# A change to a kernel

A Trainium2 kernel in raw Bass. Each change is traced through the code before it is run; then its result is given, and at the end why.

## The inputs

From the reference program:

~~~python
kernel_name = 'mk_prb_d1_jaxref_r8_b47a8b'
~~~

The reference program's inputs, by name, type and shape:

~~~text
L0_attn_query: float32 [2, 512, 256]
L0_attn_w_q: float32 [256, 2048]
L0_attn_b_q: float32 [2048]
L0_attn_w_k: float32 [256, 2048]
L0_attn_b_k: float32 [2048]
L0_attn_w_v: float32 [256, 2048]
L0_attn_b_v: float32 [2048]
L0_attn_w_o: float32 [2048, 256]
L0_attn_b_o: float32 [256]
L0_ffn_gate_w: float32 [60, 256]
L0_ffn_shared_gate_w: float32 [1, 256]
L0_ffn_w13: float32 [60, 352, 256]
L0_ffn_w2: float32 [60, 256, 176]
L0_ffn_se_gate_up_w: float32 [1408, 256]
L0_ffn_se_down_w: float32 [256, 704]
~~~

## The kernel

This version passes the check below. Parts that the changes do not touch are left out, as marked.

~~~python
from contextlib import ExitStack
# ... lines 2 to 7 stand in the diff
ALU = mybir.AluOpType
ACT = mybir.ActivationFunctionType
AX = mybir.AxisListType
P = 128
BATCH, SEQ, D = 2, 512, 256
TOK = BATCH * SEQ
TT = TOK // P
QT = SEQ // P
HC = D // P
NH, HD = 16, 128
UNITS = BATCH * NH
E, TOPK, I = 60, 4, 176
IH = I // 2
SHARED = 4
SCALE = float(HD) ** -0.5
MASKED = -1e10
# ... lines 24 to 33 stand in the diff
    with ExitStack() as ctx:
        def sb(name, shape, dt=F32):
            return ctx.enter_context(nc.sbuf_tensor(name, shape, dt))
        def sem(name):
            return ctx.enter_context(nc.semaphore(name))
        x_slots = nc.dram_tensor("x_slots", [TILES * P, D], F32)
        y_slots = nc.dram_tensor("y_slots", [TILES * P, D], F32)
        banks = [ctx.enter_context(nc.psum_tensor(f"bank{k}", [P, 512], F32)) for k in range(8)]
# ... lines 42 to 111 stand in the diff
        y_st = [sem(f"y_st{k}") for k in range(RING)]
# ... lines 113 to 122 stand in the diff
            sem("rt_" + n) for n in ("shift", "exp", "chosen", "ntile", "owner"))
        count_ps, start_ps, owner_ps = sem("count_ps"), sem("start_ps"), sem("owner_ps")
        slots_rdy, owners_rdy, sgate_rdy = sem("slots_rdy"), sem("owners_rdy"), sem("sgate_rdy")
        s_h, s_sil, s_hid, s_hTp, s_hT, s_y, s_acc = (
            sem("s_" + n) for n in ("h", "sil", "hid", "hTp", "hT", "y", "acc"))
# ... lines 128 to 137 stand in the diff
        def _(sp):
# ... lines 139 to 147 stand in the diff
                if due(i - RING + 1):
                    sp.wait_ge(e_xTp, i - RING + 1)
                if due(i - RING + 1):
                    sp.wait_ge(e_h, i - RING + 1)
                if due(i - RING + 1):
                    sp.wait_ge(e_y, i - RING + 1)
                e = sp.value_load(owners[0:1, bass.ds(i, 1)], min_val=0, max_val=E - 1)
                sp.dma_start(x_t[:, k, :], x_slots[bass.ds(i * P, P), :]).then_inc(ld_tile[k], 16)
                sp.dma_start(wup[:, k, :], w_up[bass.ds(e, 1)].rearrange("s p n -> p (s n)")).then_inc(ld_tile[k], 16)
                sp.dma_start(wdn[:, k, :], w_down[bass.ds(e, 1)].rearrange("s p n -> p (s n)")).then_inc(ld_tile[k], 16)
            for i in range(RING):
                load_tile(i, i)
            with sp.Fori(1, TILES // RING) as n:
                for k in range(RING):
                    load_tile(n * RING + k, k)
            for i in range(TILES // RING * RING, TILES):
# ... lines 164 to 182 stand in the diff
            for t in range(TT):
                sp.wait_ge(total, t + 1)
                sp.dma_start(out[t * P:(t + 1) * P, :], acc[:, t, :]).then_inc(out_st, 16)
            sp.wait_ge(out_st, 16 * TT)
        def combine(pool, n):
            t, j = divmod(n, TOPK)
            weight = top[:, t, j:j + 1]
            sums_before = (TOPK - 1) * t + max(j - 1, 0)
            pool.wait_ge(fetched[n % 4], 16 * (n // 4 + 1))
            if due(sums_before):
                pool.wait_ge(summed, sums_before)
            into = moe[:, t, :] if j == 0 else part[:, :]
            pool.tensor_scalar(into, got[:, n % 4, :], weight, None, ALU.mult).then_inc(scaled, 1)
            if j:
                pool.wait_ge(scaled, n + 1)
                pool.tensor_tensor(moe[:, t, :], moe[:, t, :], part[:, :], ALU.add).then_inc(summed, 1)
        @block.gpsimd
        def _(pool):
            pool.memset(zeros[:, :], 0.0).then_inc(const0, 1)
            pool.memset(ident[:, :], 0.0).then_inc(const1, 1)
            pool.memset(identb[:, :], 0.0).then_inc(const1, 1)
            pool.memset(maskb[:, :], 0.0).then_inc(const1, 1)
            pool.memset(earlier[:, :], 1.0).then_inc(const1, 1)
            pool.memset(upto[:, :], 1.0).then_inc(const1, 1)
            pool.memset(onesb[:, :], 1.0).then_inc(const1, 1)
            pool.wait_ge(const1, 6)
            for m in (ident, identb):
                pool.affine_select(out=m[:, :], in_=m[:, :], compare_op=ALU.not_equal, fill=1.0,
                                   base=0, pattern=[[-1, P]], channel_multiplier=1).then_inc(const2, 1)
            pool.affine_select(out=maskb[:, :], in_=maskb[:, :], compare_op=ALU.is_ge, fill=MASKED / SCALE,
                               base=0, pattern=[[-1, P]], channel_multiplier=1).then_inc(const2, 1)
            pool.affine_select(out=earlier[:, :], in_=earlier[:, :], compare_op=ALU.is_ge, fill=0.0,
                               base=-1, pattern=[[1, P]], channel_multiplier=-1).then_inc(const2, 1)
            pool.affine_select(out=upto[:, :], in_=upto[:, :], compare_op=ALU.is_ge, fill=0.0,
# ... lines 217 to 244 stand in the diff
            for n in range(2 * HC):
                c, g = n % HC, n // HC
                for m in range(4):
                    t = 4 * g + m
                    pe.wait_ge(xn_rdy, t + 1)
                    ins = pe.transpose(banks[n][:, m * P:(m + 1) * P], xn[:, t, c * P:(c + 1) * P], ident[:, :])
                ins.then_inc(xnT_ps, 1)
            pe.wait_ge(xnT_rdy, 4)
            pe.wait_ge(ld_gates, 16)
            for t in range(TT):
                for c in range(HC):
# ... lines 256 to 261 stand in the diff
                    pe.matmul(banks[5][:, t * E:(t + 1) * E], (earlier if s == t else onesb)[:, :],
                              chosen[:, s, :], start=s == 0, stop=s == t)
# ... lines 264 to 269 stand in the diff
            pe.wait_ge(rt_owner, 1)
            pe.matmul(banks[6][0:1, 0:P], ownerb[:, :], identb[:, :], start=True, stop=True).then_inc(owner_ps, 1)
            pe.wait_ge(ld_shared, 32)
            last = SHARED * TT - 1
            def s_step(k, q, t):
# ... lines 275 to 308 left out
            pe.wait_ge(s_acc, last + 1)
            def e_step(i, j):
# ... lines 311 to 330 left out
                if not static or 0 <= i + 2 < TILES:
                    k, b = (j + 2) % RING, j % 2
                    if static:
                        pe.wait_ge(ld_tile[k], 48 * ((i + 2) // RING + 1))
                    else:
                        pe.wait_ge(ld_tile[k], 48 * (1 + (j + 2) // RING) + (i - j) * (48 // RING))
# ... lines 337 to 341 left out
                if not static or 0 <= i - 1 < TILES:
# ... lines 343 to 345 left out
                    if due(i - 2):
                        pe.wait_ge(e_yc, i - 2)
                    for c in range(2):
                        ins = pe.matmul(banks[6 + b][:, 0:D], hT[:, b, c * P:(c + 1) * P],
                                        wdn[:, k, c * D:(c + 1) * D], start=c == 0, stop=c == 1)
# ... lines 351 to 405 stand in the diff
                                               prob[:, P_AT[q] + k * P:P_AT[q] + (k + 1) * P], ident[:, :])
                            at += P
                    ins.then_inc(a_tp, 1)
# ... lines 409 to 415 stand in the diff
                    elif h == 0:
                        pe.wait_ge(a_vs, u + 3 + g)
                    else:
# ... lines 419 to 437 stand in the diff
                    project(u + 1, (j + 1) % 4, n + (j == 3))
                if exists(u, UNITS):
                    transposes(u)
                if exists(u - 1, UNITS):
                    output(u - 1, (j - 1) % 4, n - (j == 0))
                if exists(u + 1, UNITS):
                    scores(u + 1)
                if exists(u, UNITS):
                    weigh(u, j)
            run_units(pe, a_step)
        @block.scalar
# ... lines 449 to 463 stand in the diff
            act.activation(sgate[:, :], logits[:, :, E:E + 1].rearrange("p t a -> p (t a)"), ACT.Exp,
                           scale=-1.0).then_inc(sg_exp, 1)
            def s_step(k, t):
                if exists(k + 1, SHARED * TT):
                    b = (t + 1) % 2
# ... lines 469 to 471 left out
                    act.activation(sil[:, b, :], banks[b][:, 0:I], ACT.Silu).then_inc(s_sil, 1)
                if exists(k, SHARED * TT):
# ... lines 474 to 477 left out
                    act.activation(hT[:, b, :], banks[2 + b][0:IH, 0:2 * P], ACT.Copy).then_inc(s_hT, 1)
            run_shared(act, lambda k, q, t: s_step(k, t))
            def e_step(i, j):
                if exists(i + 1, TILES):
# ... lines 482 to 485 left out
                    act.activation(sil[:, b, :], banks[b][:, 0:I], ACT.Silu).then_inc(e_sil, 1)
                if exists(i, TILES):
# ... lines 488 to 491 left out
                    act.activation(hT[:, b, :], banks[2 + b][0:IH, 0:2 * P], ACT.Copy).then_inc(e_hT, 1)
                if exists(i - 2, TILES):
                    k = (j - 2) % RING
                    if due(i - 1):
                        act.wait_ge(e_yc, i - 1)
                    act.dma_start(y_slots[bass.ds((i - 2) * P, P), :], y_sb[:, k, :]).then_inc(y_st[k], 16)
# ... lines 498 to 532 stand in the diff
            chain = [0]
            def link(ins):
                chain[0] += 1
                ins.then_inc(dve_chain, 1)
                dve.wait_ge(dve_chain, chain[0])
# ... lines 538 to 544 left out
            dve.tensor_scalar(vareps[:, :], mv[:, :, 1], EPS, None, ALU.add).then_inc(var_rdy, 1)
            dve.wait_ge(root_rdy, 1)
            link(dve.reciprocal(rstd[:, :], root[:, :]))
            link(dve.tensor_tensor(root[:, :], rstd[:, :], rstd[:, :], ALU.mult))
            link(dve.tensor_tensor(root[:, :], root[:, :], vareps[:, :], ALU.mult))
            link(dve.tensor_scalar(root[:, :], root[:, :], -0.5, 1.5, ALU.mult, ALU.add))
            link(dve.tensor_tensor(rstd[:, :], rstd[:, :], root[:, :], ALU.mult))
            for t in range(TT):
# ... lines 553 to 560 stand in the diff
            dve.wait_ge(const2, 7)
            link(dve.tensor_reduce(lmax[:, :], logits, AX.X, ALU.max))
            dve.tensor_tensor(shifted[:, :, :], logits, lmax[:, :, None].to_broadcast(over), ALU.subtract).then_inc(rt_shift, 1)
            dve.wait_ge(rt_exp, 1)
            link(dve.tensor_reduce(psum_e[:, :], probs[:, :, :], AX.X, ALU.add))
# ... lines 566 to 574 left out
            for j in range(TOPK):
                ins = dve.tensor_tensor(onehot[:, j], iota_e[:, None, :].to_broadcast(over),
                                        topf[:, :, j:j + 1].to_broadcast(over), ALU.is_equal)
            link(ins)
            for j in range(2):
# ... lines 580 to 585 stand in the diff
            dve.tensor_scalar(ntileb[:, :], ntile[:, :], ROUND, None, ALU.subtract).then_inc(rt_ntile, 1)
            dve.wait_ge(start_ps, 1)
            link(dve.tensor_scalar(ends[:, :], banks[7][:, 64:64 + E], iota_p[:, 0:1], None, ALU.is_le))
            link(dve.tensor_reduce(owner[:, :], ends[:, :], AX.X, ALU.add))
            dve.tensor_scalar(ownerb[:, :], owner[:, :], float(E - 1), None, ALU.min).then_inc(rt_owner, 1)
# ... lines 591 to 596 left out
            dve.tensor_copy(slot[:, :, :], slotf[:, :, :]).then_inc(slots_rdy, 1)
            dve.wait_ge(owner_ps, 1)
            dve.tensor_copy(owners[:, :], banks[6][0:1, 0:P]).then_inc(owners_rdy, 1)
            dve.wait_ge(sg_exp, 1)
            link(dve.tensor_scalar(sgate[:, :], sgate[:, :], 1.0, None, ALU.add))
            dve.reciprocal(sgate[:, :], sgate[:, :]).then_inc(sgate_rdy, 1)
            dve.wait_ge(sgate_rdy, 1)
            dve.wait_ge(acc_init, 1)
            def s_step(k, t):
                if exists(k + 1, SHARED * TT):
# ... lines 607 to 610 left out
                    dve.tensor_tensor(hid[:, b, :], sil[:, b, :], banks[b][:, I:2 * I], ALU.mult).then_inc(s_hid, 1)
                if exists(k - 1, SHARED * TT):
# ... lines 613 to 617 left out
                    dve.scalar_tensor_tensor(out=acc[:, t0, :], in0=banks[6 + b][:, 0:D], scalar=sgate[:, t0:t0 + 1],
                                             in1=acc[:, t0, :], op0=ALU.mult, op1=ALU.add).then_inc(s_acc, 1)
            run_shared(dve, lambda k, q, t: s_step(k, t))
            def e_step(i, j):
                if exists(i + 1, TILES):
# ... lines 623 to 626 left out
                    dve.tensor_tensor(hid[:, b, :], sil[:, b, :], banks[b][:, I:2 * I], ALU.mult).then_inc(e_hid, 1)
                if exists(i + 2, TILES):
# ... lines 629 to 632 left out
                    dve.tensor_copy(xT[:, b, :], banks[4 + b][:, 0:HC * P]).then_inc(e_xT, 1)
                if exists(i - 1, TILES):
                    b, k = (j - 1) % 2, (j - 1) % RING
                    if due(i):
                        dve.wait_ge(e_y, i)
                    if isinstance(i, int):
                        if due(16 * ((i - 1) // RING)):
                            dve.wait_ge(y_st[k], 16 * ((i - 1) // RING))
                    else:
# ... lines 642 to 678 stand in the diff
                        for m in range(2):
                            q = 2 * g + m
                            to = acc[:, (j0 // 2) * QT + q, :]
                            ins = dve.scalar_tensor_tensor(out=to, in0=banks[6 + g][:, m * D:(m + 1) * D],
                                                           scalar=rsum[:, j0 % 2, q:q + 1], in1=to,
                                                           op0=ALU.mult, op1=ALU.add)
# ... lines 685 to 696 stand in the diff
            for t in range(TT):
                dve.tensor_tensor(acc[:, t, :], acc[:, t, :], moe[:, t, :], ALU.add).then_inc(total, 1)
def exists(index, count):
    return not isinstance(index, int) or 0 <= index < count
# ... lines 701 to 727 left out
def kernel(L0_attn_query, L0_attn_w_q, L0_attn_b_q, L0_attn_w_k, L0_attn_b_k, L0_attn_w_v, L0_attn_b_v,
# ... lines 729 to 738 left out
    w_qk = f(np.concatenate([by_head(L0_attn_w_q).reshape(NH, P, HC * HD), by_head(L0_attn_w_k).reshape(NH, P, HC * HD),
                             column(L0_attn_b_q), column(L0_attn_b_k)], axis=2))
    w_v = f(np.asarray(L0_attn_w_v).reshape(HC, P, NH // 2, 2 * HD).transpose(2, 1, 0, 3).reshape(NH // 2, P, HC * 2 * HD))
    w_o = f(np.asarray(L0_attn_w_o).reshape(NH, HD, D))
    gate_up = np.asarray(L0_ffn_se_gate_up_w).reshape(2, SHARED, I, D).transpose(1, 0, 2, 3).reshape(SHARED, 2 * I, D)
    down = np.asarray(L0_ffn_se_down_w).reshape(D, SHARED, I).transpose(1, 0, 2)
    up_all = np.concatenate([np.asarray(L0_ffn_w13), gate_up])
    down_all = np.concatenate([np.asarray(L0_ffn_w2), down])
    w_up = f(up_all.transpose(0, 2, 1).reshape(E + SHARED, HC, P, 2 * I).transpose(0, 2, 1, 3).reshape(E + SHARED, P, HC * 2 * I))
    w_down = f(down_all.transpose(0, 2, 1).reshape(E + SHARED, 2, IH, D).transpose(0, 2, 1, 3).reshape(E + SHARED, IH, 2 * D))
# ... lines 749 to 755 stand in the diff
    args = [nc.dram_tensor(name, a.shape, mybir.dt.from_np(a.dtype), kind="ExternalInput").ap() for name, a in arrays.items()]
    out = nc.dram_tensor("out", (TOK, D), F32, kind="ExternalOutput").ap()
    layer_kernel(nc, *args, out)
    r = run_bass_kernel_spmd(nc, [arrays], core_ids=[0])
    return r.results[0]["out"].reshape(BATCH, SEQ, D)
~~~

## The check

Each version is built for the chip and then run in the instruction-level simulator with its race detector on. The run must end, and the outputs must be finite and agree with the reference within bounds. A version can fail by a data race, a semaphore race, a deadlock, NaN or inf, wrong values, a read of memory that it has not written, or a refusal by the build. The simulator fills memory that was never written with NaN and refuses most reads of bytes that still belong to an earlier tile.

## Change 1, to the kernel above

~~~diff
--- before.py
+++ after.py
@@ -2,6 +2,7 @@
 import concourse.bass as bass
 from concourse import mybir
 F32 = mybir.dt.float32
+F32R = mybir.dt.float32r
 BF16 = mybir.dt.bfloat16
 I32 = mybir.dt.int32
 U32 = mybir.dt.uint32
@@ -24,10 +25,17 @@
 EPS = 1e-5
 TILES = (TOK * TOPK + E * (P - 1)) // P
 RING = 8
+ZERO_PARTS = 16
 ROUND = 1.5 * 2 ** 23
-P_AT = {0: 0, 2: 128, 1: 512, 3: 768}
-PT_AT = {0: 0, 1: 512, 3: 896, 2: 1024}
-PCOLS = 1280
+P_AT = (0, P, 3 * P, 6 * P)
+PCOLS = 10 * P
+PT_AT = {0: 0, 3: 4 * P, 1: 6 * P, 2: 9 * P}
+PT_COLS = 11 * P
+PT_FROM = (0, P, 2 * P, 2 * P)
+SCORES = ((0, 0, 0, 2 * P), (1, 0, 2 * P, 2 * P), (2, 1, 0, 3 * P), (3, 2, 0, 4 * P))
+TRANSPOSED = ((3, 0, PT_AT[0], 4 * P), (4, 0, PT_AT[3] + P, 4 * P), (1, 0, PT_AT[2], 2 * P))
+PASSES = ((1, 0), (0, 1), (0, 0))
+HI, LO = 0, 1
 def due(count):
     return not isinstance(count, int) or count > 0
 def layer_kernel(nc, x, w_qk, w_v, w_o, b_v, b_o, gates, w_up, w_down, out):
@@ -42,70 +50,83 @@
         ident = sb("ident", [P, P])
         identb = sb("identb", [P, P], BF16)
         maskb = sb("maskb", [P, P], BF16)
-        earlier = sb("earlier", [P, P], BF16)
-        upto = sb("upto", [P, P], BF16)
-        onesb = sb("onesb", [P, P], BF16)
-        iota_e = sb("iota_e", [P, E])
-        iota_p = sb("iota_p", [P, 1])
-        zeros = sb("zeros", [P, TILES * D // 8])
-        x_sb = sb("x_sb", [P, TT, D])
-        xn = sb("xn", [P, TT, D])
-        xnT = sb("xnT", [P, HC, TOK])
         acc = sb("acc", [P, TT, D])
         moe = sb("moe", [P, TT, D])
-        bo_sb = sb("bo_sb", [P, D])
-        bv_sb = sb("bv_sb", [P, NH * HD])
-        stats = sb("stats", [P, TT, 6])
-        mv = sb("mv", [P, TT, 2])
-        rstd = sb("rstd", [P, TT])
-        vareps = sb("vareps", [P, TT])
-        root = sb("root", [P, TT])
-        gates_sb = sb("gates_sb", [P, HC, E + 1])
-        lmax = sb("lmax", [P, TT])
-        shifted = sb("shifted", [P, TT, E])
-        probs = sb("probs", [P, TT, E])
-        psum_e = sb("psum_e", [P, TT])
+        xnT_r = sb("xnT_r", [P, 2, HC, TOK], F32R)
         top = sb("top", [P, TT, 8])
-        topi = sb("topi", [P, TT, 8], U32)
-        topf = sb("topf", [P, TT, 8])
-        onehot = sb("onehot", [P, TOPK, TT, E])
-        pair = sb("pair", [P, 2, TT, E])
-        chosen = sb("chosen", [P, TT, E], BF16)
-        ntile = sb("ntile", [E, P])
-        ntileb = sb("ntileb", [E, P], BF16)
-        ends = sb("ends", [P, E])
-        base = sb("base", [P, E])
-        place = sb("place", [P, TT, E])
-        slotf = sb("slotf", [P, TOPK, TT])
         slot = sb("slot", [P, TOPK, TT], I32)
-        owner = sb("owner", [P, 1])
-        ownerb = sb("ownerb", [P, 1], BF16)
-        owners = sb("owners", [1, P], I32)
-        sgate = sb("sgate", [P, TT])
-        wup_sh = sb("wup_sh", [P, SHARED, HC * 2 * I])
-        wdn_sh = sb("wdn_sh", [IH, SHARED, 2 * D])
-        x_t = sb("x_t", [P, RING, D])
-        wup = sb("wup", [P, RING, HC * 2 * I])
-        wdn = sb("wdn", [IH, RING, 2 * D])
-        xT = sb("xT", [P, 2, HC * P])
-        sil = sb("sil", [P, 2, I])
-        hid = sb("hid", [P, 2, I])
-        hT = sb("hT", [IH, 2, 2 * P])
         y_sb = sb("y_sb", [P, RING, D])
         got = sb("got", [P, 4, D])
         part = sb("part", [P, D])
-        wqk_sb = sb("wqk_sb", [P, 2, 2 * HC * HD + 2])
-        wv_sb = sb("wv_sb", [P, HC * 2 * HD])
-        wo_sb = sb("wo_sb", [P, 2, D])
-        qT = sb("qT", [P, SEQ])
-        kT = sb("kT", [P, SEQ])
-        v_sb = sb("v_sb", [P, 2, QT, 2 * HD])
-        prob = sb("prob", [P, PCOLS])
-        probT = sb("probT", [P, PCOLS])
-        oT = sb("oT", [P, SEQ])
+        wqk_in = sb("wqk_in", [P, 2, 2 * HC * HD + 2])
+        wv_in = sb("wv_in", [P, HC * 2 * HD])
+        wo_in = sb("wo_in", [P, 2, D])
+        bias_qk = sb("bias_qk", [P, 2, 2])
+        wqk_r = sb("wqk_r", [P, 2, 2, 2 * HC * HD], F32R)
+        wv_r = sb("wv_r", [P, 2, HC * 2 * HD], F32R)
+        wo_r = sb("wo_r", [P, 2, 2, D], F32R)
         nmax = sb("nmax", [P, 2, QT])
+        nmaxs = sb("nmaxs", [P, 2, QT])
         sums = sb("sums", [P, 2, QT])
         rsum = sb("rsum", [P, 2, QT])
+        early = ExitStack()
+        def sb1(name, shape, dt=F32):
+            return early.enter_context(nc.sbuf_tensor(name, shape, dt))
+        earlier = sb1("earlier", [P, P], BF16)
+        upto = sb1("upto", [P, P], BF16)
+        onesb = sb1("onesb", [P, P], BF16)
+        iota_e = sb1("iota_e", [P, E])
+        iota_p = sb1("iota_p", [P, 1])
+        zeros = sb1("zeros", [P, TILES * D // ZERO_PARTS])
+        x_sb = sb1("x_sb", [P, TT, D])
+        xn = sb1("xn", [P, TT, D])
+        xnT = sb1("xnT", [P, HC, TOK])
+        bo_sb = sb1("bo_sb", [P, D])
+        bvT = sb1("bvT", [P, NH])
+        stats = sb1("stats", [P, TT, 6])
+        mv = sb1("mv", [P, TT, 2])
+        rstd = sb1("rstd", [P, TT])
+        vareps = sb1("vareps", [P, TT])
+        root = sb1("root", [P, TT])
+        gates_sb = sb1("gates_sb", [P, HC, E + 1])
+        lmax = sb1("lmax", [P, TT])
+        shifted = sb1("shifted", [P, TT, E])
+        probs = sb1("probs", [P, TT, E])
+        psum_e = sb1("psum_e", [P, TT])
+        topi = sb1("topi", [P, TT, 8], U32)
+        topf = sb1("topf", [P, TT, 8])
+        onehot = sb1("onehot", [P, TOPK, TT, E])
+        pair = sb1("pair", [P, 2, TT, E])
+        chosen = sb1("chosen", [P, TT, E], BF16)
+        ntile = sb1("ntile", [E, P])
+        ntileb = sb1("ntileb", [E, P], BF16)
+        ends = sb1("ends", [P, E])
+        base = sb1("base", [P, E])
+        place = sb1("place", [P, TT, E])
+        slotf = sb1("slotf", [P, TOPK, TT])
+        owner = sb1("owner", [P, 1])
+        ownerb = sb1("ownerb", [P, 1], BF16)
+        owners = sb1("owners", [1, P], I32)
+        sgate = sb1("sgate", [P, TT])
+        wup_sh = sb1("wup_sh", [P, SHARED, HC * 2 * I])
+        wdn_sh = sb1("wdn_sh", [IH, SHARED, 2 * D])
+        x_t = sb1("x_t", [P, RING, D])
+        wup = sb1("wup", [P, RING, HC * 2 * I])
+        wdn = sb1("wdn", [IH, RING, 2 * D])
+        xT = sb1("xT", [P, 2, HC * P])
+        sil = sb1("sil", [P, 2, I])
+        hid = sb1("hid", [P, 2, I])
+        hT = sb1("hT", [IH, 2, 2 * P])
+        wo_all = wup[:, :, :].rearrange("p k n -> p (k n)")[:, 0:NH * D]
+        early.close()
+        qT_r = sb("qT_r", [P, 2, SEQ], F32R)
+        kT_r = sb("kT_r", [P, 2, SEQ], F32R)
+        v_r = sb("v_r", [P, 2, 2, QT, 2 * HD], F32R)
+        prob = sb("prob", [P, PCOLS])
+        probT_r = sb("probT_r", [P, 2, PT_COLS], F32R)
+        oT_r = sb("oT_r", [P, 2, SEQ], F32R)
+        def value(ap):
+            return ap.bitcast(F32)
         ld_x, ld_gates, ld_bias, ld_shared = sem("ld_x"), sem("ld_gates"), sem("ld_bias"), sem("ld_shared")
         zeroed, scattered, out_st = sem("zeroed"), sem("scattered"), sem("out_st")
         ld_tile = [sem(f"ld_tile{k}") for k in range(RING)]
@@ -113,10 +134,14 @@
         fetched = [sem(f"fetched{k}") for k in range(4)]
         ld_qk = [sem(f"ld_qk{k}") for k in range(2)]
         ld_o = [sem(f"ld_o{k}") for k in range(2)]
-        ld_v = sem("ld_v")
+        ld_v, ld_wo_all = sem("ld_v"), sem("ld_wo_all")
+        split_qk = [sem(f"split_qk{k}") for k in range(2)]
+        split_o = [sem(f"split_o{k}") for k in range(2)]
+        split_v, split_hi, bias_cp = sem("split_v"), sem("split_hi"), sem("bias_cp")
         const0, const1, const2 = sem("const0"), sem("const1"), sem("const2")
         dve_chain, xn_rdy = sem("dve_chain"), sem("xn_rdy")
         var_rdy, root_rdy = sem("var_rdy"), sem("root_rdy")
+        bias_ps, xnT_hi, xnT_lo = sem("bias_ps"), sem("xnT_hi"), sem("xnT_lo")
         xnT_ps, xnT_rdy, acc_init = sem("xnT_ps"), sem("xnT_rdy"), sem("acc_init")
         gate_ps, sg_exp = sem("gate_ps"), sem("sg_exp")
         rt_shift, rt_exp, rt_chosen, rt_ntile, rt_owner = (
@@ -128,10 +153,11 @@
         e_xTp, e_xT, e_h, e_sil, e_hid, e_hTp, e_hT, e_y, e_yc = (
             sem("e_" + n) for n in ("xTp", "xT", "h", "sil", "hid", "hTp", "hT", "y", "yc"))
         scaled, summed = sem("scaled"), sem("summed")
-        a_q, a_k, a_v, a_qs, a_ks, a_vs = (sem("a_" + n) for n in ("q", "k", "v", "qs", "ks", "vs"))
-        a_s, a_max, a_exp, a_tp, a_pt, a_ptd, a_pv, a_ot = (
-            sem("a_" + n) for n in ("s", "max", "exp", "tp", "pt", "ptd", "pv", "ot"))
-        a_rs, a_out, a_acc = sem("a_rs"), sem("a_out"), sem("a_acc")
+        a_q, a_k, a_v, a_qh, a_kh, a_vh, a_qs, a_ks, a_vs = (
+            sem("a_" + n) for n in ("q", "k", "v", "qh", "kh", "vh", "qs", "ks", "vs"))
+        a_s, a_mx, a_max, a_exp, a_tp, a_pth, a_pt, a_pv, a_oth, a_ot = (
+            sem("a_" + n) for n in ("s", "mx", "max", "exp", "tp", "pth", "pt", "pv", "oth", "ot"))
+        a_rs, a_out, a_acc, pad_rdy = sem("a_rs"), sem("a_out"), sem("a_acc"), sem("pad_rdy")
         total = sem("total")
         block = ctx.enter_context(nc.Block())
         @block.sync
@@ -139,9 +165,11 @@
             sp.dma_start(x_sb[:, :, :], x.rearrange("(t p) d -> p t d", p=P)).then_inc(ld_x, 16)
             sp.dma_start(gates_sb[:, :, :], gates).then_inc(ld_gates, 16)
             sp.dma_start(bo_sb[:, :], b_o.to_broadcast([P, D])).then_inc(ld_bias, 16)
-            sp.dma_start(bv_sb[:, :], b_v.to_broadcast([P, NH * HD])).then_inc(ld_bias, 16)
+            sp.dma_start(bvT[:, :], b_v).then_inc(ld_bias, 16)
+            sp.dma_start(wo_all.rearrange("p (h n) -> p h n", n=D), w_o.rearrange("h p n -> p h n")).then_inc(ld_wo_all, 16)
             sp.dma_start(wup_sh[:, :, :], w_up[E:E + SHARED].rearrange("s p n -> p s n")).then_inc(ld_shared, 16)
             sp.dma_start(wdn_sh[:, :, :], w_down[E:E + SHARED].rearrange("s p n -> p s n")).then_inc(ld_shared, 16)
+            sp.wait_ge(bias_ps, 1)
             sp.wait_ge(owners_rdy, 1)
             sp.wait_ge(scattered, 16 * TOPK * TT)
             def load_tile(i, k):
@@ -164,19 +192,16 @@
                 load_tile(i, i % RING)
             def load_pair(n):
                 for h in range(2):
-                    if due(4 * n - 1 + h):
-                        sp.wait_ge(a_qs, 4 * n - 1 + h)
-                    if due(4 * n - 1 + h):
-                        sp.wait_ge(a_ks, 4 * n - 1 + h)
-                    sp.dma_start(wqk_sb[:, h, :], w_qk[bass.ds(2 * n + h, 1)].rearrange("s p n -> p (s n)")).then_inc(ld_qk[h], 16)
-                    if h == 0:
-                        if due(4 * n):
-                            sp.wait_ge(a_v, 4 * n)
-                        sp.dma_start(wv_sb[:, :], w_v[bass.ds(n, 1)].rearrange("s p n -> p (s n)")).then_inc(ld_v, 16)
+                    if due(n):
+                        sp.wait_ge(split_qk[h], n)
+                    sp.dma_start(wqk_in[:, h, :], w_qk[bass.ds(2 * n + h, 1)].rearrange("s p n -> p (s n)")).then_inc(ld_qk[h], 16)
+                if due(n):
+                    sp.wait_ge(split_v, n)
+                sp.dma_start(wv_in[:, :], w_v[bass.ds(n, 1)].rearrange("s p n -> p (s n)")).then_inc(ld_v, 16)
                 for h in range(2):
-                    if due(2 * (4 * n - 1 + h)):
-                        sp.wait_ge(a_out, 2 * (4 * n - 1 + h))
-                    sp.dma_start(wo_sb[:, h, :], w_o[bass.ds(2 * n + h, 1)].rearrange("s p n -> p (s n)")).then_inc(ld_o[h], 16)
+                    if due(n):
+                        sp.wait_ge(split_o[h], n)
+                    sp.dma_start(wo_in[:, h, :], w_o[bass.ds(2 * n + h, 1)].rearrange("s p n -> p (s n)")).then_inc(ld_o[h], 16)
             load_pair(0)
             with sp.Fori(1, NH // 2) as n:
                 load_pair(n)
@@ -217,28 +242,47 @@
                                base=0, pattern=[[1, P]], channel_multiplier=-1).then_inc(const2, 1)
             pool.iota(iota_e[:, :], pattern=[[1, E]], base=0, channel_multiplier=0, allow_small_or_imprecise_dtypes=True).then_inc(const2, 1)
             pool.iota(iota_p[:, :], pattern=[[1, 1]], base=0, channel_multiplier=1, allow_small_or_imprecise_dtypes=True).then_inc(const2, 1)
-            pool.wait_ge(zeroed, 16 * 8)
+            pool.wait_ge(zeroed, 16 * ZERO_PARTS)
             pool.wait_ge(slots_rdy, 1)
             for t in range(TT):
                 for j in range(TOPK):
                     pool.indirect_dma_start(
                         out=x_slots[:, :], out_offset=bass.IndirectOffsetOnAxis(ap=slot[:, j, t:t + 1], axis=0),
                         in_=xn[:, t, :], in_offset=None).then_inc(scattered, 16)
-            for k in range(RING):
-                pool.wait_ge(y_st[k], 16 * ((TILES - 1 - k) // RING + 1))
-            n = 0
-            for t in range(TT):
+            def split(source, hi, lo, n, done):
+                pool.tensor_copy(hi, source).then_inc(split_hi, 1)
+                pool.wait_ge(split_hi, n + 1)
+                pool.tensor_tensor(lo, source, value(hi), ALU.subtract).then_inc(done, 1)
+            for n in range(NH // 2):
+                for h in range(2):
+                    pool.wait_ge(ld_qk[h], 16 * n + 16)
+                    if due(n):
+                        pool.wait_ge(a_k, 4 * n - 1 + h)
+                        pool.wait_ge(a_qs, 4 * n - 1 + h)
+                        pool.wait_ge(a_ks, 4 * n - 1 + h)
+                    pool.tensor_copy(bias_qk[:, h, :], wqk_in[:, h, 4 * HD:4 * HD + 2]).then_inc(bias_cp, 1)
+                    split(wqk_in[:, h, 0:4 * HD], wqk_r[:, h, HI, :], wqk_r[:, h, LO, :], 5 * n + 2 * h, split_qk[h])
+                    if h == 0:
+                        pool.wait_ge(ld_v, 16 * n + 16)
+                        if due(n):
+                            pool.wait_ge(a_v, 4 * n)
+                        split(wv_in[:, :], wv_r[:, HI, :], wv_r[:, LO, :], 5 * n + 1, split_v)
+                for h in range(2):
+                    pool.wait_ge(ld_o[h], 16 * n + 16)
+                    if due(n):
+                        pool.wait_ge(a_out, 2 * (4 * n - 1 + h))
+                    split(wo_in[:, h, :], wo_r[:, h, HI, :], wo_r[:, h, LO, :], 5 * n + 3 + h, split_o[h])
+                if n == 0:
+                    for k in range(RING):
+                        pool.wait_ge(y_st[k], 16 * ((TILES - 1 - k) // RING + 1))
                 for j in range(TOPK):
-                    if due(n - 3):
-                        pool.wait_ge(scaled, n - 3)
+                    if due(n):
+                        pool.wait_ge(scaled, TOPK * (n - 1) + j + 1)
                     pool.indirect_dma_start(
-                        out=got[:, n % 4, :], out_offset=None, in_=y_slots[:, :],
-                        in_offset=bass.IndirectOffsetOnAxis(ap=slot[:, j, t:t + 1], axis=0)).then_inc(fetched[n % 4], 16)
-                    if n >= 2:
-                        combine(pool, n - 2)
-                    n += 1
-            for m in (n - 2, n - 1):
-                combine(pool, m)
+                        out=got[:, j, :], out_offset=None, in_=y_slots[:, :],
+                        in_offset=bass.IndirectOffsetOnAxis(ap=slot[:, j, n:n + 1], axis=0)).then_inc(fetched[j], 16)
+                for j in range(TOPK):
+                    combine(pool, TOPK * n + j)
         @block.tensor
         def _(pe):
             pe.wait_ge(const2, 7)
@@ -256,6 +300,12 @@
                     ins = pe.matmul(banks[4][:, t * 64:t * 64 + E + 1], xnT[:, c, t * P:(t + 1) * P],
                                     gates_sb[:, c, :], start=c == 0, stop=c == HC - 1)
             ins.then_inc(gate_ps, 1)
+            pe.wait_ge(ld_wo_all, 16)
+            pe.wait_ge(ld_bias, 32)
+            for h in range(NH):
+                ins = pe.matmul(banks[7][:, 256:512], bvT[:, h:h + 1].to_broadcast([P, P]),
+                                wo_all[:, h * D:(h + 1) * D], start=h == 0, stop=h == NH - 1)
+            ins.then_inc(bias_ps, 1)
             pe.wait_ge(rt_chosen, 1)
             for t in range(TT):
                 for s in range(t + 1):
@@ -264,6 +314,7 @@
             for t in range(TT):
                 ins = pe.matmul(banks[6][0:E, 0:P], chosen[:, t, :], onesb[:, :], start=t == 0, stop=t == TT - 1)
             ins.then_inc(count_ps, 1)
+            pe.wait_ge(acc_init, 1)
             pe.wait_ge(rt_ntile, 1)
             pe.matmul(banks[7][:, 0:E], ntileb[:, :], earlier[0:E, 0:E], start=True, stop=True)
             pe.matmul(banks[7][:, 64:64 + E], ntileb[:, :], upto[0:E, 0:E], start=True, stop=True).then_inc(start_ps, 1)
@@ -351,55 +402,55 @@
                     ins.then_inc(e_y, 1)
             run_tiles(pe, e_step)
             pe.wait_ge(e_yc, TILES)
+            def three(out_, stationary, moving, first=True, last=True):
+                for m, (a, b) in enumerate(PASSES):
+                    ins = pe.matmul(out_, stationary(a), moving(b), start=first and m == 0, stop=last and m == 2)
+                return ins
             def project(u, j, n):
                 h, b = j % 2, j // 2
-                pe.wait_ge(ld_qk[h], 16 * n + 16)
+                pe.wait_ge(split_qk[h], n + 1)
                 for which, done in ((0, a_q), (1, a_k)):
                     if isinstance(u, int) and u == 1:
                         pe.wait_ge(a_vs, 1 + which)
                     elif isinstance(u, int) and u == 2:
                         pe.wait_ge((a_qs, a_ks)[which], 2)
-                    else:
-                        if due(2 * (u - 3) + 1 + which):
-                            pe.wait_ge(a_acc, 2 * (u - 3) + 1 + which)
+                    elif due(u):
+                        pe.wait_ge(a_acc, 2 * (u - 3) + 1 + which)
                     for c in range(HC):
                         at = (which * HC + c) * HD
-                        ins = pe.matmul(banks[6 + which][:, :], wqk_sb[:, h, at:at + HD],
-                                        xnT[:, c, b * SEQ:(b + 1) * SEQ], start=c == 0, stop=c == HC - 1)
+                        ins = three(banks[6 + which][:, :], lambda a: wqk_r[:, h, a, at:at + HD],
+                                    lambda a: xnT_r[:, a, c, b * SEQ:(b + 1) * SEQ], c == 0, c == HC - 1)
                     ins.then_inc(done, 1)
                 if h == 0:
-                    pe.wait_ge(ld_v, 16 * n + 16)
+                    pe.wait_ge(split_v, n + 1)
                     for g in range(2):
                         pe.wait_ge((a_qs, a_ks)[g], u + 1)
                         for m in range(2):
                             t = b * QT + 2 * g + m
                             for c in range(HC):
-                                ins = pe.matmul(banks[6 + g][:, m * 2 * HD:(m + 1) * 2 * HD],
-                                                xnT[:, c, t * P:(t + 1) * P],
-                                                wv_sb[:, c * 2 * HD:(c + 1) * 2 * HD], start=c == 0, stop=c == HC - 1)
+                                ins = three(banks[6 + g][:, m * 2 * HD:(m + 1) * 2 * HD],
+                                            lambda a: xnT_r[:, a, c, t * P:(t + 1) * P],
+                                            lambda a: wv_r[:, a, c * 2 * HD:(c + 1) * 2 * HD], c == 0, c == HC - 1)
                         ins.then_inc(a_v, 1)
             def scores(u):
                 pe.wait_ge(a_qs, u + 1)
                 pe.wait_ge(a_ks, u + 1)
-                if due(3 * u):
+                if due(u):
                     pe.wait_ge(a_exp, 3 * u)
-                if due(2 * u):
-                    pe.wait_ge(a_pt, 2 * u)
-                for q, bank, at in ((0, 0, 0), (2, 0, P), (1, 1, 0), (3, 2, 0)):
-                    keys = (q + 1) * P
-                    pe.matmul(banks[bank][:, at:at + keys], qT[:, q * P:(q + 1) * P], kT[:, 0:keys],
-                              start=True, stop=False)
-                    ins = pe.matmul(banks[bank][:, at + q * P:at + keys], identb[:, :], maskb[:, :],
+                    pe.wait_ge(a_pt, 3 * u)
+                for q, bank, at, keys in SCORES:
+                    three(banks[bank][:, at:at + keys], lambda a: qT_r[:, a, q * P:(q + 1) * P],
+                          lambda a: kT_r[:, a, 0:keys], last=False)
+                    ins = pe.matmul(banks[bank][:, at + q * P:at + (q + 1) * P], identb[:, :], maskb[:, :],
                                     start=False, stop=True)
                     if q:
                         ins.then_inc(a_s, 1)
             def transposes(u):
                 pe.wait_ge(a_exp, 3 * u + 3)
-                if due(2 * u):
-                    pe.wait_ge(a_pt, 2 * u)
                 if due(u):
-                    pe.wait_ge(a_ptd, u)
-                for bank, at, keys in ((3, 0, (0,)), (4, 0, (1, 3)), (1, 2 * P, (2,))):
+                    pe.wait_ge(a_pt, 3 * u)
+                for bank, keys in ((3, (0,)), (4, (3, 1)), (1, (2,))):
+                    at = 0
                     for k in keys:
                         for q in range(k, QT):
                             ins = pe.transpose(banks[bank][:, at:at + P],
@@ -409,7 +460,7 @@
             def output(u, j, n):
                 h = j % 2
                 pe.wait_ge(a_ot, u + 1)
-                pe.wait_ge(ld_o[h], 16 * n + 16)
+                pe.wait_ge(split_o[h], n + 1)
                 for g in range(2):
                     if isinstance(u, int) and u + 2 >= UNITS:
                         pe.wait_ge(a_acc, 2 * u - 1 + g)
@@ -419,19 +470,21 @@
                         pe.wait_ge((a_qs, a_ks)[g], u + 3)
                     for m in range(2):
                         q = 2 * g + m
-                        ins = pe.matmul(banks[6 + g][:, m * D:(m + 1) * D], oT[:, q * P:(q + 1) * P],
-                                        wo_sb[:, h, :], start=True, stop=True)
+                        ins = three(banks[6 + g][:, m * D:(m + 1) * D], lambda a: oT_r[:, a, q * P:(q + 1) * P],
+                                    lambda a: wo_r[:, h, a, :])
                     ins.then_inc(a_out, 1)
             def weigh(u, j):
                 h, b = j % 2, j // 2
-                pe.wait_ge(a_pt, 2 * u + 2)
-                pe.wait_ge(a_ptd, u + 1)
+                pe.wait_ge(a_pt, 3 * u + 3)
                 pe.wait_ge(a_vs, u + 2 - h)
                 if due(u):
                     pe.wait_ge(a_ot, u)
+                else:
+                    pe.wait_ge(pad_rdy, 1)
                 for k in range(QT):
-                    ins = pe.matmul(banks[5][:, k * P:SEQ], v_sb[:, b, k, h * HD:(h + 1) * HD],
-                                    probT[:, PT_AT[k]:PT_AT[k] + SEQ - k * P], start=k == 0, stop=k == QT - 1)
+                    cols = SEQ - PT_FROM[k]
+                    ins = three(banks[5][:, PT_FROM[k]:SEQ], lambda a: v_r[:, a, b, k, h * HD:(h + 1) * HD],
+                                lambda a: probT_r[:, a, PT_AT[k]:PT_AT[k] + cols], k == 0, k == QT - 1)
                 ins.then_inc(a_pv, 1)
             def a_step(u, j, n):
                 if exists(u + 1, UNITS):
@@ -449,15 +502,17 @@
         def _(act):
             act.wait_ge(const0, 1)
             flat = x_slots.rearrange("(p r) d -> p (r d)", p=P)
-            width = TILES * D // 8
-            for k in range(8):
+            width = TILES * D // ZERO_PARTS
+            for k in range(ZERO_PARTS):
                 act.dma_start(flat[:, k * width:(k + 1) * width], zeros[:, :]).then_inc(zeroed, 16)
             act.wait_ge(var_rdy, 1)
             act.activation(root[:, :], vareps[:, :], ACT.Sqrt).then_inc(root_rdy, 1)
             for n in range(2 * HC):
                 c, g = n % HC, n // HC
                 act.wait_ge(xnT_ps, n + 1)
-                act.activation(xnT[:, c, g * 4 * P:(g + 1) * 4 * P], banks[n][:, :], ACT.Copy).then_inc(xnT_rdy, 1)
+                cols = slice(g * 4 * P, (g + 1) * 4 * P)
+                act.activation(xnT[:, c, cols], banks[n][:, :], ACT.Copy).then_inc(xnT_rdy, 1)
+                act.activation(xnT_r[:, HI, c, cols], banks[n][:, :], ACT.Copy).then_inc(xnT_hi, 1)
             act.wait_ge(rt_shift, 1)
             act.activation(probs[:, :, :], shifted[:, :, :], ACT.Exp).then_inc(rt_exp, 1)
             logits = banks[4][:, :].rearrange("p (t e) -> p t e", e=64)
@@ -498,35 +553,42 @@
             run_tiles(act, e_step)
             def a_step(u, j, n):
                 if exists(u + 1, UNITS):
-                    h = (j + 1) % 2
+                    h, b = (j + 1) % 2, ((j + 1) % 4) // 2
+                    if due(u + 1):
+                        act.wait_ge(a_s, 3 * (u + 1))
+                    act.wait_ge(a_q, u + 2)
+                    act.activation(qT_r[:, HI, :], banks[6][:, :], ACT.Identity, bias=bias_qk[:, h, 0:1]).then_inc(a_qh, 1)
                     act.wait_ge(a_k, u + 2)
-                    if due(3 * (u + 1)):
-                        act.wait_ge(a_s, 3 * (u + 1))
-                    act.activation(kT[:, :], banks[7][:, :], ACT.Identity,
-                                   bias=wqk_sb[:, h, 4 * HD + 1:4 * HD + 2]).then_inc(a_ks, 1)
+                    act.activation(kT_r[:, HI, :], banks[7][:, :], ACT.Identity, bias=bias_qk[:, h, 1:2]).then_inc(a_kh, 1)
+                    if h == 0:
+                        if due(u - 1):
+                            act.wait_ge(a_pv, u - 1)
+                        for g in range(2):
+                            act.wait_ge(a_v, u + 2 + g)
+                            act.activation(v_r[:, HI, b, 2 * g:2 * g + 2, :].rearrange("p t n -> p (t n)"),
+                                           banks[6 + g][:, :], ACT.Copy).then_inc(a_vh, 1)
                 if exists(u, UNITS):
-                    act.wait_ge(a_tp, 3 * u + 1)
                     if due(u):
                         act.wait_ge(a_pv, u)
-                    act.activation(probT[:, 0:SEQ], banks[3][:, :], ACT.Copy).then_inc(a_pt, 1)
-                    act.wait_ge(a_tp, 3 * u + 3)
-                    act.activation(probT[:, 2 * SEQ:PCOLS], banks[1][:, 2 * P:SEQ], ACT.Copy).then_inc(a_pt, 1)
+                    for m, (bank, at, to, cols) in enumerate(TRANSPOSED):
+                        act.wait_ge(a_tp, 3 * u + 1 + m)
+                        act.activation(probT_r[:, HI, to:to + cols], banks[bank][:, at:at + cols], ACT.Copy).then_inc(a_pth, 1)
                 if exists(u + 1, UNITS):
                     b = (j + 1) % 2
-                    if due(3 * (u + 1)):
+                    if due(u + 1):
                         act.wait_ge(a_tp, 3 * (u + 1))
-                    for q, bank, at in ((0, 0, 0), (2, 0, P), (1, 1, 0), (3, 2, 0)):
-                        act.wait_ge(a_max, 3 * (u + 1) + 1 + bank)
+                    act.wait_ge(a_max, u + 2)
+                    for q, bank, at, _ in SCORES:
                         keys = (q + 1) * P
                         ins = act.activation(prob[:, P_AT[q]:P_AT[q] + keys], banks[bank][:, at:at + keys], ACT.Exp,
-                                             bias=nmax[:, b, q:q + 1], accum_out=sums[:, b, q:q + 1])
+                                             bias=nmaxs[:, b, q:q + 1], scale=SCALE, accum_out=sums[:, b, q:q + 1])
                         if q:
                             ins.then_inc(a_exp, 1)
                 if exists(u, UNITS):
                     act.wait_ge(a_pv, u + 1)
-                    if due(2 * u):
+                    if due(u):
                         act.wait_ge(a_out, 2 * u)
-                    act.activation(oT[:, :], banks[5][:, :], ACT.Copy).then_inc(a_ot, 1)
+                    act.activation(oT_r[:, HI, :], banks[5][:, :], ACT.Copy).then_inc(a_oth, 1)
             run_units(act, a_step)
         @block.vector
         def _(dve):
@@ -553,8 +615,13 @@
                 dve.tensor_scalar(xn[:, t, :], x_sb[:, t, :], mv[:, t, 0:1], rstd[:, t:t + 1],
                                   ALU.subtract, ALU.mult).then_inc(xn_rdy, 1)
             dve.wait_ge(ld_bias, 32)
-            dve.tensor_tensor(acc[:, :, :], x_sb[:, :, :], bo_sb[:, None, :].to_broadcast([P, TT, D]),
-                              ALU.add).then_inc(acc_init, 1)
+            link(dve.tensor_tensor(acc[:, :, :], x_sb[:, :, :], bo_sb[:, None, :].to_broadcast([P, TT, D]), ALU.add))
+            for n in range(2 * HC):
+                c, g = n % HC, n // HC
+                cols = slice(g * 4 * P, (g + 1) * 4 * P)
+                dve.wait_ge(xnT_hi, n + 1)
+                dve.tensor_tensor(xnT_r[:, LO, c, cols], banks[n][:, :], value(xnT_r[:, HI, c, cols]),
+                                  ALU.subtract).then_inc(xnT_lo, 1)
             logits = banks[4][:, :].rearrange("p (t e) -> p t e", e=64)[:, :, 0:E]
             over = [P, TT, E]
             dve.wait_ge(gate_ps, 1)
@@ -580,6 +647,9 @@
                 ins = dve.tensor_tensor(pair[:, j], onehot[:, 2 * j], onehot[:, 2 * j + 1], ALU.add)
             link(ins)
             dve.tensor_tensor(chosen[:, :, :], pair[:, 0], pair[:, 1], ALU.add).then_inc(rt_chosen, 1)
+            dve.wait_ge(bias_ps, 1)
+            dve.tensor_tensor(acc[:, :, :], acc[:, :, :], banks[7][:, None, 256:512].to_broadcast([P, TT, D]),
+                              ALU.add).then_inc(acc_init, 1)
             dve.wait_ge(count_ps, 1)
             link(dve.tensor_scalar(ntile[:, :], banks[6][0:E, 0:P], float(P - 1), 1.0 / P, ALU.add, ALU.mult))
             link(dve.tensor_scalar(ntile[:, :], ntile[:, :], -(P - 1) / (2.0 * P), ROUND, ALU.add, ALU.add))
@@ -642,37 +712,35 @@
                         dve.wait_ge(y_st[k], (i - j) * (16 // RING) - (16 if j == 0 else 0))
                     dve.tensor_copy(y_sb[:, k, :], banks[6 + b][:, 0:D]).then_inc(e_yc, 1)
             run_tiles(dve, e_step)
+            for a in (HI, LO):
+                ins = dve.memset(value(probT_r[:, a, PT_AT[3]:PT_AT[3] + P]), 0.0)
+            ins.then_inc(pad_rdy, 1)
             def a_step(u, j, n):
                 if exists(u + 1, UNITS):
-                    j1, n1 = (j + 1) % 4, n + (j == 3)
+                    j1 = (j + 1) % 4
                     h, b = j1 % 2, j1 // 2
-                    dve.wait_ge(a_q, u + 2)
-                    if due(3 * (u + 1)):
-                        dve.wait_ge(a_s, 3 * (u + 1))
-                    dve.tensor_scalar(qT[:, :], banks[6][:, :], wqk_sb[:, h, 4 * HD:4 * HD + 1], SCALE,
-                                      ALU.add, ALU.mult).then_inc(a_qs, 1)
+                    for which, (hi_done, to, done) in enumerate(((a_qh, qT_r, a_qs), (a_kh, kT_r, a_ks))):
+                        dve.wait_ge(hi_done, u + 2)
+                        dve.scalar_tensor_tensor(out=to[:, LO, :], in0=banks[6 + which][:, :],
+                                                 scalar=bias_qk[:, h, which:which + 1], in1=value(to[:, HI, :]),
+                                                 op0=ALU.add, op1=ALU.subtract).then_inc(done, 1)
                     if h == 0:
-                        if due(u - 1):
-                            dve.wait_ge(a_pv, u - 1)
-                        bias = bv_sb[:, bass.ds(n1 * 2 * HD, 2 * HD)]
                         for g in range(2):
-                            dve.wait_ge(a_v, u + 2 + g)
-                            for m in range(2):
-                                ins = dve.tensor_tensor(v_sb[:, b, 2 * g + m, :], banks[6 + g][:, m * 2 * HD:(m + 1) * 2 * HD],
-                                                        bias, ALU.add)
-                            ins.then_inc(a_vs, 1)
+                            dve.wait_ge(a_vh, u + 2 + g)
+                            tiles = slice(2 * g, 2 * g + 2)
+                            dve.tensor_tensor(v_r[:, LO, b, tiles, :], banks[6 + g][:, :].rearrange("p (t n) -> p t n", t=2),
+                                              value(v_r[:, HI, b, tiles, :]), ALU.subtract).then_inc(a_vs, 1)
                 if exists(u, UNITS):
-                    dve.wait_ge(a_tp, 3 * u + 2)
-                    if due(u):
-                        dve.wait_ge(a_pv, u)
-                    dve.tensor_copy(probT[:, SEQ:2 * SEQ], banks[4][:, :]).then_inc(a_ptd, 1)
+                    for m, (bank, at, to, cols) in enumerate(TRANSPOSED):
+                        dve.wait_ge(a_pth, 3 * u + 1 + m)
+                        dve.tensor_tensor(probT_r[:, LO, to:to + cols], banks[bank][:, at:at + cols],
+                                          value(probT_r[:, HI, to:to + cols]), ALU.subtract).then_inc(a_pt, 1)
                     dve.wait_ge(a_exp, 3 * u + 3)
                     dve.reciprocal(rsum[:, j % 2, :], sums[:, j % 2, :]).then_inc(a_rs, 1)
                 if exists(u - 1, UNITS):
                     j0 = (j - 1) % 4
-                    if due(u):
-                        dve.wait_ge(a_rs, u)
-                    if due(2 * (u - 1)):
+                    dve.wait_ge(a_rs, u)
+                    if due(u - 1):
                         dve.wait_ge(a_acc, 2 * (u - 1))
                     for g in range(2):
                         dve.wait_ge(a_out, 2 * (u - 1) + 1 + g)
@@ -685,12 +753,16 @@
                         ins.then_inc(a_acc, 1)
                 if exists(u + 1, UNITS):
                     b = (j + 1) % 2
-                    for q, bank, at in ((0, 0, 0), (2, 0, P), (1, 1, 0), (3, 2, 0)):
+                    for q, bank, at, _ in SCORES:
                         dve.wait_ge(a_s, 3 * (u + 1) + 1 + bank)
                         ins = dve.tensor_reduce(nmax[:, b, q:q + 1], banks[bank][:, at:at + (q + 1) * P],
                                                 AX.X, ALU.max, negate=True)
-                        if q:
-                            ins.then_inc(a_max, 1)
+                    ins.then_inc(a_mx, 1)
+                    dve.wait_ge(a_mx, u + 2)
+                    dve.tensor_scalar(nmaxs[:, b, :], nmax[:, b, :], SCALE, None, ALU.mult).then_inc(a_max, 1)
+                if exists(u, UNITS):
+                    dve.wait_ge(a_oth, u + 1)
+                    dve.tensor_tensor(oT_r[:, LO, :], banks[5][:, :], value(oT_r[:, HI, :]), ALU.subtract).then_inc(a_ot, 1)
             run_units(dve, a_step)
             dve.wait_ge(summed, (TOPK - 1) * TT)
             dve.wait_ge(a_acc, 2 * UNITS)
@@ -749,7 +821,7 @@
     gates = f(np.concatenate([np.asarray(L0_ffn_gate_w), np.asarray(L0_ffn_shared_gate_w)]).T.reshape(HC, P, E + 1).transpose(1, 0, 2))
     arrays = {
         "x": f(np.asarray(L0_attn_query).reshape(TOK, D)), "w_qk": w_qk, "w_v": w_v, "w_o": w_o,
-        "b_v": f(np.asarray(L0_attn_b_v).reshape(1, NH * HD)), "b_o": f(np.asarray(L0_attn_b_o).reshape(1, D)),
+        "b_v": f(np.asarray(L0_attn_b_v).reshape(NH, HD).T), "b_o": f(np.asarray(L0_attn_b_o).reshape(1, D)),
         "gates": gates, "w_up": w_up, "w_down": w_down,
     }
     nc = bacc.Bacc("TRN2", target_bir_lowering=False, num_devices=1)
~~~

### Trace

1. The diff, hunk by hunk.
   - Constants: F32R, ZERO_PARTS=16, new P_AT, PT_AT, PT_FROM, SCORES, TRANSPOSED, PASSES.
   - SBUF: HI/LO F32R buffers. An `early` stack is closed before `qT_r … oT_r` are allocated, so these overlay early names. `wo_all` is a view of `wup`.
   - Semaphores: split_*, a_*h, a_mx, pad_rdy, bias_*.
   - SP: `bvT` and `wo_all` loads, a `bias_ps` wait, new load_pair waits.
   - Pool: 16 zero parts, the `split` loop, regrouped gathers.
   - PE: bias matmuls in bank 7, an `acc_init` wait, `three` passes, new score and transpose layout.
   - ACT: HI copies, Exp with scale.
   - DVE: LO subtractions, bias added to acc, pad memset, nmaxs.
   - Host: b_v transposed.

2. Does the SBUF total fit? Lasting names: masks 1024, acc and moe 16384, xnT_r 16384, top and slot 384, y_sb 8192, got and part 5120, staging 8224, weight splits 16384, the rest 128; 72224 bytes. The early names add about 127600, the late ones 45056 in the same place. The peak is near 199800 bytes; the Trainium skill's SBUF page gives about 208 KiB usable (212992). It fits.

3. Which early bytes do the late buffers cover? Late offsets: qT_r 0, kT_r 4096, v_r 8192, prob 24576, probT_r 29696, oT_r 40960 to 45056. Early names there run from `earlier` through zeros, x_sb, xn, xnT, bo_sb and topf into onehot (about 37756 to 45436). `wup`, `sgate` and `owners` lie beyond; `top` and `slot` became lasting names.
   - Can a late write meet an early reader? The first ACT write waits `a_q`, after PE's `pe.wait_ge(e_yc, TILES)`. That count comes from DVE's last tile copies, behind all its early reads. The zeros DMAs are behind `zeroed`, the xn scatters behind `scattered`, which SP awaits before tile loads. PE's mask and xnT reads precede its projections.
   - The pad memsets cover bytes 31744–32256 and 37376–37888 (bo_sb, topi, topf, onehot). They follow `run_tiles(dve, e_step)`; the bo_sb DMA was awaited by `ld_bias, 32`. Ordered.

4. Does `wo_all` collide with tile loads in `wup`? It needs 16·256 = 4096 columns of 8·704 = 5632. PE reads after `ld_wo_all, 16`; SP takes `sp.wait_ge(bias_ps, 1)` before `load_tile`. That closes it.

5. Zeroing: TILES = 91, so width = 91·256/16 = 1456 and 16 parts give 23296 columns, the whole flat row. Pool waits 256, equal to 16 DMAs.

6. Value bias. Softmax rows sum to one, so b_v·w_o adds a constant row. Stationary `bvT[:, h:h+1]` broadcast to 128 columns times each wo block yields that row on every partition. `ld_bias, 32` is the total of both bias DMAs. Can PE's start matmuls hit bank 7 during DVE's read? `pe.wait_ge(acc_init, 1)` precedes them. Can that wait deadlock? DVE needs only `bias_ps` after `rt_chosen`, and PE issues both bias and count work before the wait. No cycle.

7. xnT_r. ACT reads bank n twice, then `xnT_hi`; DVE waits n+1 and reads the same bank. The next PE use of banks 0–3 is after `acc_init`, which DVE increments behind these reads. `xnT_lo` is never awaited, but projections stand behind e_yc from the same in-order engine.

8. Pool splits. `split_hi` bases per n are 5n, 5n+1, 5n+2, 5n+3, 5n+4, in issue order. At n=1, h=0: a_k, a_qs and a_ks ≥3 means unit 2 is done, the last with head 0 of pair 0; h=1 asks 4. wv asks a_v 4, two batches times two banks. wo asks a_out 6 and 8, outputs through units 2 and 3. At n=7: 27, 28 and a_out 54, 56. Correct.
   - Is `bias_qk` guarded, with `bias_cp` unawaited? It is followed by the split, which releases PE, whose a_q releases ACT. The GPSIMD page says each core does its shares in order, with completion needing all eight cores; the later LO completion therefore covers it. Its reuse is held by a_qs and a_ks.
   - Deadlock? The wo split for n=1, h=1 needs output(3), in step 4, whose project(5) needs `split_qk[1]` 2, done before any wo split. SP waits n on counters filled in the preceding trip. Closed.

9. Gathers: `got[:, j]` waits scaled 4(n−1)+j+1, exactly the earlier reader. At n=1, j=0 it is 1; at n=7, j=3 it is 28. combine's m%4 equals j.

10. Scores. Bank 0 holds q0 in columns 0–255 and q1 in 256–511; bank 1 q2 in 0–383; bank 2 q3. Does q1's start harm q0? It clears bits only, and q0's group is complete. a_s is 1, 2, 3 for banks 0, 1, 2, matching `1 + bank`. Extra q0 columns come from written kT and are never read. a_max becomes u+2 after `a_mx`; Exp uses SCALE·x − SCALE·max, matching unscaled q.

11. Transposes. Bank 3: k0 to 0–511. Bank 4: k3/q3 to 640–767, k1 to 768–1151. Bank 1: k2 to 1152–1407. weigh reads k3 from 512 over 256 columns: zero pad, then q3, landing in output 256–511. The pads are written once, awaited by `pad_rdy` at u=0 and outside every TRANSPOSED range. Bank 1 is rewritten only after `a_exp, 3u+3`; scores(u+1) waits `a_pt` 3(u+1), after both readers.

12. Banks 6 and 7, and buffer reuse. project(1) awaits a_vs 1 and 2; project(2) a_qs and a_ks 2; project(3) a_acc 1 and 2. Now a_qs, a_ks and a_vs come from DVE after ACT's HI read, so each covers both readers. v HI at unit u+1 waits a_pv u−1, finishing the pair four units back. oT HI waits a_out 2u; bank 5 is held by a_ot u. In the last step, output(31) awaits a_acc 61 and 62, the two halves of output(30).

13. Does a unit step cycle? PE projects; ACT HI, then DVE LO release it. transposes(u) needs exp(u) from the previous step. ACT probT HI needs weigh(u−1); DVE LO then releases scores(u+1); output(u−1) needs the previous step's a_ot. oT HI and LO need only weigh(u) and output(u−1). Every wait points backward.

14. Legality: DVE LO operations take one PSUM input and one SBUF input; Pool touches SBUF only; matmul passes pair F32R with F32R. The memset through an F32 view feeds an F32R matmul; the Trainium skill does not say whether the builder objects, and zero is exact. run_units itself is left out.

15. Weighing: no fault appeared. The riskiest new access is ACT's first `qT_r` write over early bytes, closed by `a_q` behind `pe.wait_ge(e_yc, TILES)`. Residual doubt is the builder's treatment of F32R views. The forecast is a pass.

Verdict before the run: it passes the check (chance of passing: 85 in 100).

### Result

The version passed the check.

## Why change 1 passed

A near version deadlocked:

~~~text
DeadlockException: Deadlock detected!
simulate(): machine quiescent with 36 timeline(s) still parked — deadlock:
  core 0 I-2145: parked on SemWait { wait: SyncWait { sync_type: semaphore, id: 137, ant_name: Some("split_v"), wait_mode: sem_ge_imm, wait_value: Some(1), wait_reg: None }, receive_overhead_ns: 12 }
  core 0 I-3732: parked on SemWait { wait: SyncWait { sync_type: semaphore, id: 186, ant_name: Some("a_v"), wait_mode: sem_ge_imm, wait_value: Some(1), wait_reg: None }, receive_overhead_ns: 8 }
[cut]
~~~

From that version to this one:

~~~diff
--- before.py
+++ after.py
@@ -262,10 +262,10 @@
                         pool.wait_ge(a_ks, 4 * n - 1 + h)
                     pool.tensor_copy(bias_qk[:, h, :], wqk_in[:, h, 4 * HD:4 * HD + 2]).then_inc(bias_cp, 1)
-                    split(wqk_in[:, h, 0:4 * HD], wqk_r[:, h, HI, :], wqk_r[:, h, LO, :], 5 * n + h, split_qk[h])
+                    split(wqk_in[:, h, 0:4 * HD], wqk_r[:, h, HI, :], wqk_r[:, h, LO, :], 5 * n + 2 * h, split_qk[h])
                     if h == 0:
                         pool.wait_ge(ld_v, 16 * n + 16)
                         if due(n):
                             pool.wait_ge(a_v, 4 * n)
-                        split(wv_in[:, :], wv_r[:, HI, :], wv_r[:, LO, :], 5 * n + 2, split_v)
+                        split(wv_in[:, :], wv_r[:, HI, :], wv_r[:, LO, :], 5 * n + 1, split_v)
                 for h in range(2):
                     pool.wait_ge(ld_o[h], 16 * n + 16)
~~~

The easiest place to break is the Pool split chain. `split` increments the single semaphore `split_hi` with each HI copy, then runs `pool.wait_ge(split_hi, n + 1)` before the LO subtraction. Its fourth argument must therefore equal the number of splits already issued.

Issue order in a trip is head 0's query/key weights, the value weights inside `if h == 0`, head 1's query/key weights, then the two output weights. The bases `5 * n + 2 * h`, `5 * n + 1` and `5 * n + 3 + h` give 0, 1, 2, 3, 4 at n = 0. Each wait asks for 1 to 5, exactly what that copy reaches.

The near version passed `5 * n + 2` for the value weights, numbering them third although they are issued second. Their copy brings `split_hi` to 2 and the wait asks for 3. The only later increments stand behind that wait in Pool's own program, so the subtraction that increments `split_v` is never issued.

The message fits: one timeline is parked on `split_v` at 1, likely PE in `project`, and one on `a_v` at 1, likely ACT behind the value projection that PE never reaches. Pool's own park is in the cut part. The rule comes from the code: a wait on a semaphore that only its own engine increments can pass only if the increments issued before it can reach its value.

On a chip. No chip run of this version is shown, and a pass in the simulator leaves that open.

The trace in hindsight. Step 8 decided it: it listed the `split_hi` bases 5n to 5n+4 "in issue order", which is the very count the near version got wrong. It did not spell out that Pool would block itself on a wrong base.



Recounted and right are the 72224 lasting bytes, the late offsets, the pads at 31744 and 37376, the width 1456, and the waits 27, 28, 54 and 56. The pass settles, for build and simulator, step 14's doubt about a memset through an F32 view feeding F32R matmuls. Steps 12 and 13 rest partly on left-out `run_units`, as step 14 says.

To carry over. When a helper takes a running count for a semaphore shared by several calls, number the calls in issue order, including those nested in a conditional inside the loop, and check that each wait asks for no more than the increments already issued before it.
